# A change to a kernel

A Trainium2 kernel in raw Bass. Each change is traced through the code before it is run; then its result is given, and at the end why.

## The inputs

From the reference program:

~~~python
kernel_name = 'mk_prb_d1_jaxref_r4_495c89'
~~~

The reference program's inputs, by name, type and shape:

~~~text
L0_attn_x: float32 [4, 1024, 512]
L0_attn_log_decay: float32 [16]
L0_attn_Wq: float32 [512, 512]
L0_attn_Wk: float32 [512, 512]
L0_attn_Wv: float32 [512, 512]
L0_attn_Wo: float32 [512, 512]
L0_attn_Wg1: float32 [512, 32]
L0_attn_Wg2: float32 [32, 512]
L0_attn_norm_w: float32 [512]
L0_ffn_Wg: float32 [512, 8]
L0_ffn_w1: float32 [8, 512, 2048]
L0_ffn_w2: float32 [8, 2048, 512]
~~~

## The kernel

This version passes the check below. Parts that the changes do not touch are left out, as marked.

~~~python
from contextlib import ExitStack
import concourse.bass as bass
import numpy as np
from concourse import mybir
F32 = mybir.dt.float32
F32R = mybir.dt.float32r
BF16 = mybir.dt.bfloat16
I32 = mybir.dt.int32
U32 = mybir.dt.uint32
ALU = mybir.AluOpType
ACT = mybir.ActivationFunctionType
AX = mybir.AxisListType
P = 128
BATCH, SEQ, D = 4, 1024, 512
TOKENS = BATCH * SEQ
TILES = TOKENS // P
CHUNKS = SEQ // P
DT = D // P
HEADS, HD = 16, 32
HPG = P // HD
GROUPS = HEADS // HPG
TPG = 4
GT = TPG * P
SUPERS = TILES // TPG
ATTN_UNITS = SUPERS * GROUPS
WSET = ("q", "k", "v", "o")
EPS = 1e-5
EXPERTS, TOP, FF = 8, 2, 2048
CAP = -(-5 * TOKENS * TOP // (4 * EXPERTS))
SLOT_TILES = CAP // P
FT = FF // P
FPC = 4
FCHUNKS = FT // FPC
BLOCKS = [4, 1, 1, 4]
LAST = len(BLOCKS) - 1
SPARES = LAST - 1
MAIN = (BLOCKS[0] + BLOCKS[LAST]) * P
FIRST = [sum(BLOCKS[:j]) for j in range(len(BLOCKS))]
COLUMN = [0, MAIN // P, MAIN // P + 1, BLOCKS[0]]
BY_ACT = [(n + 1) // 2 for n in BLOCKS]
BY_DVE = [n // 2 for n in BLOCKS]
REC = 2 + EXPERTS
PAD_ROWS = max(BLOCKS) * P
DROPPED = 2 * EXPERTS * CAP
UNITS = 8
UNITS_PER_EXPERT = 2 * FT
WEIGHT_UNITS = 4 * DT
def build(nc, x, log_decay, wq, wk, wv, wo, wg1, wg2, norm_w, w_route, w1, w2, out):
    assert sum(BLOCKS) * P == CAP and CAP % P == 0 and set(BLOCKS[1:LAST]) == {1}
    xn_dram = nc.dram_tensor("xn_rows", (TOKENS, D), F32, kind="Internal").ap()
    table = nc.dram_tensor("slot_table", (EXPERTS * CAP, REC), F32, kind="Internal").ap()
# ... lines 52 to 56 left out
    with ExitStack() as ctx:
        attention_only, experts_only = ExitStack(), ExitStack()
        def sb(name, shape, dt=F32, where=ctx):
            return where.enter_context(nc.sbuf_tensor(name, shape, dt))
        def sem(name):
            return ctx.enter_context(nc.semaphore(name))
# ... lines 63 to 71 left out
        def asb(name, shape, dt=F32):
            return sb(name, shape, dt, attention_only)
# ... lines 74 to 84 left out
        ld_row = asb("ld_row", [P, HEADS])
        ld_col = asb("ld_col", [P, GROUPS])
# ... lines 87 to 91 left out
        before = asb("before", [P, P], BF16)
# ... lines 93 to 107 left out
        update = asb("update", [P, TPG, P])
# ... lines 109 to 149 left out
        def esb(name, shape, dt=F32):
            return sb(name, shape, dt, experts_only)
        w1_hi, w1_lo, w2_hi, w2_lo = ([None] * FCHUNKS for _ in range(4))
        def ffn_chunk(c):
            for name, parts in (("w1_hi", w1_hi), ("w1_lo", w1_lo), ("w2_hi", w2_hi), ("w2_lo", w2_lo)):
                parts[c] = esb(f"{name}{c}", [P, FPC, D], F32R)
# ... lines 156 to 164 left out
        raw = esb("raw_weights", [P, UNITS, D])
        y = esb("y", [P, max(BLOCKS), D])
        experts_only.close()
        banks = [ctx.enter_context(nc.psum_tensor(f"bank{i}", [P, D], F32)) for i in range(8)]
        proj, sc, o_bank, t_bank = banks[0:2], banks[2:6], banks[6], banks[7]
        y_bank, xt_bank, h_bank = [banks[0], banks[1], banks[6], banks[7]], banks[2:4], banks[4:6]
        xn_bank = [sc[0], sc[1], proj[0], proj[1]]
        last_out_bank = [proj[0], proj[1], t_bank, o_bank]
        LOGITS, COUNTS = slice(0, TPG * EXPERTS), slice(TPG * EXPERTS, (2 * TPG + 1) * EXPERTS)
        names = """decays_loaded small_loaded norm_col_halved consts_made tables_made tables_masked decay_made carry_zero diff_ready
            xn_ready xn_turned xnT_hi_made xnT_lo_made var_ready rstd_ready
            q_projected k_projected v_projected small_projected gate_projected
            q_ready k_ready v_ready g1_hi_made g1_lo_made tanh_ready
            qd_ready kdT_ready kd_turned kd_ready scored masked updated states_ready attended
            gated_ready gated_turned squared mean_sq_ready head_scale_ready normed_ready
            oT_hi_made oT_lo_made out_projected y_ready
            logits_copied logits_turned logits_read takes_ready counted counts_read slots_ready routed
            attn_w_hi attn_w_lo small_hi small_lo
            table_init pads_init dve_step
# ... lines 184 to 188 left out
        S = {n: sem(n) for n in names}
# ... lines 190 to 199 left out
        def wait(eng, *pairs):
            for s, v in pairs:
                if v > 0:
                    eng.wait_ge(S[s] if isinstance(s, str) else s, v)
        def expert_blocks(eng, e, main, spare, skipped):
            wait(eng, ("spare_known", 1))
            used = [eng.value_load(spare_used[0:1, i, e:e + 1], min_val=0, max_val=1) for i in range(SPARES)]
            main(0)
            for i in range(SPARES):
                with eng.If(used[i] > 0):
                    spare(1 + i)
                with eng.Else():
                    for name, count in skipped:
                        eng.sem_inc(S[f"{name}{1 + i}"], count)
            main(LAST)
        def turns(j, follows):
            if j == 0:
                tiles = [(i, nj) for nj in range(1, LAST + 1) for i in range(BLOCKS[nj])]
                return dict(zip(range(3, FT, 2), tiles))
            if j == LAST and follows:
                return dict(zip(range(4, FT, 3), [(i, 0) for i in range(BLOCKS[0])]))
            return {}
        def main_added(counts, e, j):
            return (counts[0] + counts[LAST]) * e + (counts[0] if j else 0)
        def main_count(e, j):
            return 2 * FT * e + (FT if j else 0)
        def evicted(e, j):
            done = [("y_by_act", main_added(BY_ACT, e, j)), ("y_by_dve", main_added(BY_DVE, e, j))]
            return done + [(f"spare_y_by_act{k}", e + (0 < k < j)) for k in range(1, LAST)]
        def split_units(j, f, follows):
            if j == 0 and f < 8:
                return [(0, 8 + 3 * f + i) for i in range(3)]
            if j == LAST and follows and 5 <= f < 13:
                return [(1, f - 5)]
            return []
        def unit_parts(u):
            c, i = u // 8, u % 8
            hi, lo = (w1_hi, w1_lo) if i < FPC else (w2_hi, w2_lo)
            return hi[c][:, i % FPC, :], lo[c][:, i % FPC, :]
        def unit_source(e, u):
            c, i = u // 8, u % 8
            if i < FPC:
                return w1[e, i * P:(i + 1) * P, c * D:(c + 1) * D]
            first = (c * FPC + i % FPC) * P
            return w2[e, first:first + P, :]
        def decay_cols(table_row):
            return table_row.unsqueeze(1).to_broadcast([P, TPG, P])
        def by_chunk(ap):
            return ap.rearrange("p (c s) -> p c s", c=TPG)
        @block.sync
        def _(sp):
            def load_x(t):
                if t >= TPG:
                    wait(sp, ("xn_ready", t - TPG + 1))
                sp.dma_start(x_in[:, t % TPG, :], x_rows[t * P:(t + 1) * P, :]).then_inc(x_in_loaded[t % TPG], 16)
            def store_xn(t):
                sp.wait_ge(S["xn_ready"], t + 1)
                sp.dma_start(xn_dram[t * P:(t + 1) * P, :], xn[:, t % TPG, :]).then_inc(xn_stored[t % TPG], 16)
            def load_residual(t):
                wait(sp, ("y_ready", t - TPG + 1))
                sp.dma_start(x_res[:, t % TPG, :], x_rows[t * P:(t + 1) * P, :]).then_inc(x_res_loaded[t % TPG], 16)
            def store_y(t):
                sp.wait_ge(S["y_ready"], t + 1)
                sp.dma_start(out[t * P:(t + 1) * P, :], y_attn[:, t % 2, :]).then_inc(y_stored[t % 2], 16)
            def load_weights(u):
                if u >= UNITS:
                    wait(sp, ("attn_w_lo", u - UNITS + 1))
                w = (wq, wk, wv, wo)[u // DT]
                sp.dma_start(attn_raw[:, u % UNITS, :], w[u % DT * P:(u % DT + 1) * P, :]).then_inc(attn_raw_loaded[u % UNITS], 16)
            for t in range(TPG):
                load_x(t)
            for u in range(UNITS):
                load_weights(u)
            sp.dma_start(small_raw[:, :, 0:HD], wg1.rearrange("(t p) n -> p t n", p=P)).then_inc(S["small_loaded"], 16)
            sp.dma_start(small_raw[:, :, HD:], w_route.rearrange("(t p) n -> p t n", p=P)).then_inc(S["small_loaded"], 16)
            for i in range(HPG):
                sp.dma_start(g2_raw[i * HD:(i + 1) * HD, :], wg2).then_inc(S["small_loaded"], 16)
            sp.dma_start(norm_col[:, :], norm_w.rearrange("(t p) -> p t", p=P),
                         allow_slow_non_contiguous=True).then_inc(S["small_loaded"], 16)
            for t in range(TPG):
                store_xn(t)
# ... lines 281 to 284 left out
            def load_unit(e, u):
                wait(sp, ("ffn_lo", UNITS_PER_EXPERT * e + u - UNITS + 1))
                sp.dma_start(raw[:, u % UNITS, :], unit_source(e, u)).then_inc(raw_loaded[u % UNITS], 16)
            for u in range(ATTN_UNITS):
                g, i = u // GROUPS, u % GROUPS
                if i == 0:
# ... lines 291 to 295 left out
                    if g == SUPERS - 1:
                        sp.wait_ge(S["xn_turned"], TILES)
                        for s in xn_stored:
                            sp.wait_ge(s, 16 * SUPERS)
                        for n in range(UNITS):
                            load_unit(0, n)
# ... lines 302 to 340 left out
        def _(pool):
            g_ = nc.gpsimd
            made = [0]
            def const(instruction):
                made[0] += 1
                instruction.then_inc(S["consts_made"], 1)
                pool.wait_ge(S["consts_made"], made[0])
            const(g_.iota(cols_past[:, :], pattern=[[1, P]], base=1, channel_multiplier=0,
                          allow_small_or_imprecise_dtypes=True))
# ... lines 350 to 352 left out
                          allow_small_or_imprecise_dtypes=True))
            const(g_.memset(minus_half[:, :], -0.5))
            const(g_.memset(ident[:, :], 0.0))
            const(g_.affine_select(out=ident[:, :], in_=ident[:, :], compare_op=ALU.not_equal, fill=1.0,
                                   base=0, pattern=[[-1, P]], channel_multiplier=1))
            def norm_scale(pair):
                j = pair % 2 * 2
                pool.wait_ge(S["var_ready"], pair + 1)
                g_.tensor_tensor(rstd[:, j:j + 2], var_eps[:, j:j + 2], minus_half[:, 0:2], ALU.pow).then_inc(S["rstd_ready"], 1)
            norm_scale(0)
            const(g_.memset(ones_f[:, :], 1.0))
            const(g_.memset(ones[:, :], 1.0))
            const(g_.iota(expert_no[:, :], pattern=[[1, EXPERTS]], base=0, channel_multiplier=0,
                          allow_small_or_imprecise_dtypes=True))
            norm_scale(1)
            const(g_.affine_select(out=before[:, :], in_=ones_f[:, :], compare_op=ALU.is_gt, fill=0.0,
                                   base=0, pattern=[[1, P]], channel_multiplier=-1))
            blocks = same_head[:, :].rearrange("p (h e) -> p h e", e=HD)
            const(g_.affine_select(out=blocks, in_=ones_f[:, :].rearrange("p (h e) -> p h e", e=HD),
# ... lines 372 to 379 left out
            def decayed_k(u):
                pool.wait_ge(S["k_ready"], u + 1)
                pool.wait_ge(S["decay_made"], 1)
                wait(pool, ("kd_turned", u))
                g_.tensor_tensor(by_chunk(kdT[:, :]), by_chunk(kT[:, :]), decay_cols(k_decay[:, u % GROUPS, :]),
                                 ALU.mult).then_inc(S["kdT_ready"], 1)
            def decayed_q(u):
                pool.wait_ge(S["q_ready"], u + 1)
                pool.wait_ge(S["decay_made"], 1)
                wait(pool, ("attended", u))
                g_.tensor_tensor(by_chunk(qdT[:, :]), by_chunk(qT[:, :]), decay_cols(q_decay[:, u % GROUPS, :]),
                                 ALU.mult).then_inc(S["qd_ready"], 1)
            def mask_tables(first, behind):
                pool.wait_ge(S["tables_made"], behind)
                g_.affine_select(out=intra_decay[:, first:behind, :], in_=intra_decay[:, first:behind, :],
                                 compare_op=ALU.is_ge, fill=0.0, base=0, pattern=[[0, behind - first], [1, P]],
                                 channel_multiplier=-1).then_inc(S["tables_masked"], 1)
            mask_tables(0, HPG)
            decayed_k(0)
            decayed_q(0)
            const(g_.memset(slot_rec[:, :, :], 0.0))
            for j, n in enumerate(BLOCKS):
                const(g_.iota(slot_rec[:, COLUMN[j]:COLUMN[j] + n, 0:1].rearrange("p j o -> p (j o)"),
                              pattern=[[P, n]], base=TOKENS, channel_multiplier=1,
                              allow_small_or_imprecise_dtypes=True))
            unused = slot_rec[:, :, :].rearrange("p j r -> p (j r)")
            parts = [(0, by_expert[:, 0:MAIN, :].rearrange("e (p j) r -> p e (j r)", p=P))]
            for i in range(SPARES):
# ... lines 408 to 416 left out
            def route(g, t, i):
                pool.wait_ge(S["slots_ready"], g + 1)
                pool.wait_ge(S["table_init"], 16 * (1 + SPARES))
                pool.indirect_dma_start(table[:, :], bass.IndirectOffsetOnAxis(ap=slot_no[:, t, i:i + 1], axis=0),
                                        record[:, t, i, :], None, bounds_check=EXPERTS * CAP - 1,
                                        oob_is_err=False).then_inc(S["routed"], 16)
            def head_scales(u):
                pool.wait_ge(S["mean_sq_ready"], u + 1)
                g_.tensor_tensor(head_scale[:, :], mean_sq[:, :], minus_half[:, :], ALU.pow).then_inc(S["head_scale_ready"], 1)
            def first_gathers():
                pool.wait_ge(S["gather_rows_ready"], 1)
                for s in xn_stored:
                    pool.wait_ge(s, 16 * SUPERS)
                for i in range(BLOCKS[0]):
                    pool.indirect_dma_start(y[:, i, :], None, xn_dram[:, :],
                                            bass.IndirectOffsetOnAxis(ap=gather_row[:, COLUMN[0] + i:COLUMN[0] + i + 1], axis=0),
                                            bounds_check=TOKENS - 1, oob_is_err=False).then_inc(first_gathered[i], 16)
            for u in range(ATTN_UNITS):
                g, i = u // GROUPS, u % GROUPS
                if u > 0:
                    head_scales(u - 1)
                else:
                    mask_tables(HPG, HEADS)
                if i == 0:
                    for t in range(2):
                        for r in range(TOP):
                            route(g, t, r)
                if u < ATTN_UNITS - 1:
                    decayed_k(u + 1)
                    decayed_q(u + 1)
                if i == 0:
                    for t in range(2, TPG):
                        for r in range(TOP):
                            route(g, t, r)
                    if g == 0:
                        norm_scale(2)
                    if g < SUPERS - 1:
                        norm_scale(2 * (g + 1) + 1)
                if i == GROUPS - 1 and g < SUPERS - 2:
                    norm_scale(2 * (g + 2))
                if u == ATTN_UNITS - 2:
                    first_gathers()
            def gather(e, j, only=None):
                for i in range(BLOCKS[j]) if only is None else only:
                    nth, col = FIRST[j] + i, COLUMN[j] + i
                    if e > 0 or nth >= BLOCKS[0] + 2:
                        wait(pool, ("x_turned", SLOT_TILES * e + nth - 1))
                    pool.indirect_dma_start(xg[:, nth % 2, :], None, xn_dram[:, :],
                                            bass.IndirectOffsetOnAxis(ap=gather_row[:, col:col + 1], axis=0),
                                            bounds_check=TOKENS - 1, oob_is_err=False).then_inc(x_gathered[nth % 2], 16)
            def scatter(e, j):
                for i in range(BLOCKS[j]):
                    if 0 < j < LAST:
                        pool.wait_ge(S[f"spare_y_by_act{j}"], e + 1)
                    else:
                        written = main_added(BY_DVE if i % 2 else BY_ACT, e, j) + i // 2 + 1
                        wait(pool, ("y_by_dve" if i % 2 else "y_by_act", written))
                    col = COLUMN[j] + i
                    pool.indirect_dma_start(out[:, :], bass.IndirectOffsetOnAxis(ap=add_row[:, col:col + 1], axis=0),
                                            y[:, i, :], None, compute_op=ALU.add).then_inc(y_added[i], 16)
            def confirm(e, j):
                for i in range(BLOCKS[j]):
                    uses = [sum(n > i for n in BLOCKS[:k]) for k in (j + 1, len(BLOCKS))]
                    wait(pool, (y_added[i], 16 * uses[1] * e + 16 * uses[0]))
                pool.sem_inc(S["adds_over"], 1)
            head_scales(ATTN_UNITS - 1)
            for s in y_stored:
                pool.wait_ge(s, 16 * TILES // 2)
            pool.wait_ge(S["pads_init"], 16)
            for e in range(EXPERTS):
                for j in range(1, LAST + 1):
                    gather(e, j)
                pool.wait_ge(S["add_rows_ready"], e + 1)
                for j in range(LAST):
                    scatter(e, j)
                    if j < LAST - 1:
                        confirm(e, j)
                if e < EXPERTS - 1:
                    pool.wait_ge(S["gather_rows_ready"], e + 2)
                    gather(e + 1, 0, (0, 1))
                confirm(e, LAST - 1)
                if e < EXPERTS - 1:
                    gather(e + 1, 0, (2, 3))
                scatter(e, LAST)
                confirm(e, LAST)
        @block.scalar
        def _(act):
            a = nc.scalar
            act.dma_start(ld_row[:, :], log_decay.partition_broadcast(P)).then_inc(S["decays_loaded"], 16)
            ld_groups = log_decay.rearrange("(g h) -> h g", h=HPG)
            for h in range(HPG):
                act.dma_start(ld_col[h * HD:(h + 1) * HD, :],
                              ld_groups[h, :].partition_broadcast(HD),
                              allow_slow_non_contiguous=True).then_inc(S["decays_loaded"], 16)
            act.wait_ge(S["decays_loaded"], 16 * (1 + HPG))
            act.wait_ge(S["consts_made"], 2)
            for i in range(GROUPS):
                a.activation(k_decay[:, i, :], cols_left[:, :], ACT.Exp, scale=ld_col[:, i:i + 1])
                a.activation(q_decay[:, i, :], cols_past[:, :], ACT.Exp, scale=ld_col[:, i:i + 1])
            a.activation(chunk_decay[:, :], ld_col[:, :], ACT.Exp, scale=float(P)).then_inc(S["decay_made"], 1)
            def decay_tables(heads):
                act.wait_ge(S["diff_ready"], 1)
                for h in heads:
                    a.activation(intra_decay[:, h, :], diff[:, :], ACT.Exp, scale=ld_row[:, h:h + 1]).then_inc(S["tables_made"], 1)
            decay_tables(range(HPG))
            def xnT_high(t):
                j = t % TPG
                act.wait_ge(S["xn_turned"], t + 1)
                wait(act, ("k_projected", GROUPS * (t // TPG)))
                a.copy(xnT_hi[:, :, j * P:(j + 1) * P],
                       xn_bank[j][:, :].rearrange("p (t c) -> p t c", t=DT)).then_inc(S["xnT_hi_made"], 1)
            def weights_high(n):
                if n == "o":
                    act.wait_ge(S["norm_col_halved"], 1)
                for t in range(DT):
                    u = WSET.index(n) * DT + t
                    act.wait_ge(attn_raw_loaded[u % UNITS], 16 * (u // UNITS + 1))
                    scale = norm_col[:, t:t + 1] if n == "o" else 1.0
                    a.activation(w_hi[n][:, t, :], attn_raw[:, u % UNITS, :], ACT.Copy, scale=scale).then_inc(S["attn_w_hi"], 1)
            def silu_q(u):
                act.wait_ge(S["q_projected"], u + 1)
                wait(act, ("qd_ready", u))
                a.activation(qT[:, :], proj[0][:, :], ACT.Silu).then_inc(S["q_ready"], 1)
            def silu_k(u):
                act.wait_ge(S["k_projected"], u + 1)
                wait(act, ("kdT_ready", u))
                a.activation(kT[:, :], proj[1][:, :], ACT.Silu).then_inc(S["k_ready"], 1)
            def silu_v(t):
                act.wait_ge(S["v_projected"], t + 1)
                a.activation(v[:, t % TPG, :], proj[1 - t % 2][:, :], ACT.Silu).then_inc(S["v_ready"], 1)
            def gate_high(g):
                act.wait_ge(S["small_projected"], g + 1)
                a.copy(g1T_parts[0:HD, :], proj[0][0:HD, :])
                a.copy(g1T_parts[HD:2 * HD, :], proj[0][0:HD, :]).then_inc(S["g1_hi_made"], 1)
                a.copy(logitsT[HD:, :], proj[0][HD:HD + EXPERTS, :]).then_inc(S["logits_copied"], 1)
            def split_high(e, u):
                act.wait_ge(raw_loaded[u % UNITS], 16 * (FPC * e + u // UNITS + 1))
                if e == 0 and u == 0:
                    act.wait_ge(S["v_projected"], TILES)
                if e == 0 and u == FPC:
                    act.wait_ge(S["q_projected"], ATTN_UNITS)
                if e == 0 and u == UNITS:
                    act.wait_ge(S["y_ready"], TILES)
                    for s in y_stored:
                        act.wait_ge(s, 16 * TILES // 2)
                a.copy(unit_parts(u)[0], raw[:, u % UNITS, :]).then_inc(S["ffn_hi"], 1)
            def oT_high(u):
                act.wait_ge(S["normed_ready"], u + 1)
                act.wait_ge(S["attn_w_lo"], WEIGHT_UNITS)
                wait(act, ("out_projected", TPG * (u // GROUPS)))
                a.copy(oT_hi[:, u % GROUPS, :], normed[:, :]).then_inc(S["oT_hi_made"], 1)
            def square(u):
                act.wait_ge(S["gated_turned"], u + 1)
                a.activation(squares[:, :], turned[:, :], ACT.Square).then_inc(S["squared"], 1)
            for t in range(TPG):
                xnT_high(t)
            weights_high("q")
            weights_high("k")
            act.wait_ge(S["small_loaded"], 16 * 7)
            a.copy(small_hi[:, :, :], small_raw[:, :, :]).then_inc(S["small_hi"], 1)
            a.copy(g2_hi[:, :], g2_raw[:, :]).then_inc(S["small_hi"], 1)
            silu_q(0)
            silu_k(0)
            weights_high("v")
            gate_high(0)
            for t in range(TPG):
                silu_v(t)
            def turned_high(m, j, i):
                act.wait_ge(S["x_turned"], m + 1)
                a.copy(xT_hi[j][:, :, i * P:(i + 1) * P],
                       xt_bank[(FIRST[j] + i) % 2][:, :].rearrange("p (t c) -> p t c", t=DT)).then_inc(S["xT_hi_made"], 1)
            for u in range(ATTN_UNITS):
                g, i = u // GROUPS, u % GROUPS
                act.wait_ge(S["kd_turned"], u + 1)
                a.copy(kd[:, :, :], by_chunk(t_bank[:, :])).then_inc(S["kd_ready"], 1)
                act.wait_ge(S["gate_projected"], u + 1)
                wait(act, ("gated_ready", u))
                a.activation(tanh_g[:, :], proj[1][:, :], ACT.Tanh, scale=0.5).then_inc(S["tanh_ready"], 1)
                if u > 0:
                    square(u - 1)
                if u == 0:
                    decay_tables(range(HPG, HEADS))
                if u < ATTN_UNITS - 1:
                    silu_q(u + 1)
                    silu_k(u + 1)
                if u == 0:
                    weights_high("o")
                if u > 0:
                    oT_high(u - 1)
                if i == 2 and g < SUPERS - 1:
                    for j in range(TPG):
                        xnT_high(TPG * (g + 1) + j)
                if i == GROUPS - 1 and g < SUPERS - 1:
                    gate_high(g + 1)
                    for j in range(TPG):
                        silu_v(TPG * (g + 1) + j)
                if u == ATTN_UNITS - GROUPS:
                    for n in range(FPC):
                        split_high(0, n)
                if u == ATTN_UNITS - 2:
                    for n in range(FPC, UNITS):
                        split_high(0, n)
# ... lines 619 to 623 left out
            def expert(e, follows):
                def rows_out(j):
                    for i in range(0, BLOCKS[j], 2):
                        col = COLUMN[j] + i
                        done = (f"spare_y_done{j}", e + 1) if 0 < j < LAST else ("y_done", main_added(BLOCKS, e, j) + i + 1)
                        act.wait_ge(S["add_rows_ready"], e + 1)
                        wait(act, done, ("adds_over", len(BLOCKS) * e + j))
                        a.activation(y[:, i, :], y_bank[i][:, :], ACT.Copy, scale=slot_gate[:, col:col + 1]
                                     ).then_inc(S[f"spare_y_by_act{j}" if 0 < j < LAST else "y_by_act"], 1)
                def main(j):
                    n, turn = BLOCKS[j], turns(j, follows)
# ... lines 635 to 647 left out
                def spare(j):
                    for c in range(FCHUNKS + 1):
                        if c < FCHUNKS:
                            act.wait_ge(S[f"spare_h_done{j}"], FCHUNKS * e + c + 1)
                            a.activation(xg[:, c % 2, :], h_bank[c % 2][:, :], ACT.Relu).then_inc(S[f"spare_h_ready{j}"], 1)
                        if c > 0:
                            wait(act, (f"spare_turned{j}", FCHUNKS * e + c))
                            a.copy(h_hi[(c - 1) % 2][:, :], xt_bank[(c - 1) % 2][:, :]).then_inc(S[f"spare_hi_made{j}"], 1)
                    rows_out(j)
# ... lines 657 to 660 left out
        def _(dve):
            v_ = nc.vector
            steps = [0]
            def step(instruction):
                steps[0] += 1
                instruction.then_inc(S["dve_step"], 1)
                dve.wait_ge(S["dve_step"], steps[0])
            def norm_pair(pair):
                j = pair % 2 * 2
                for i in (j, j + 1):
                    dve.wait_ge(x_in_loaded[i], 16 * (pair // 2 + 1))
                    last = v_.bn_stats(stats[:, i, :], x_in[:, i, :])
                step(last)
                v_.bn_aggr(moments[:, j, :], stats[:, j, :])
                step(v_.bn_aggr(moments[:, j + 1, :], stats[:, j + 1, :]))
                v_.tensor_scalar(var_eps[:, j:j + 2], moments[:, j:j + 2, 1], EPS, None, ALU.add).then_inc(S["var_ready"], 1)
            def normalise(t):
                j = t % TPG
                dve.wait_ge(S["rstd_ready"], t // 2 + 1)
                wait(dve, (xn_stored[j], 16 * (t // TPG)), ("xn_turned", t - TPG + 1))
                v_.tensor_scalar(xn[:, j, :], x_in[:, j, :], moments[:, j, 0:1], rstd[:, j:j + 1],
                                 ALU.subtract, ALU.mult).then_inc(S["xn_ready"], 1)
            def xnT_low(t):
                j = t % TPG
                cols = slice(j * P, (j + 1) * P)
                dve.wait_ge(S["xnT_hi_made"], t + 1)
                v_.tensor_tensor(xnT_lo[:, :, cols], xn_bank[j][:, :].rearrange("p (t c) -> p t c", t=DT),
                                 xnT_hi[:, :, cols].bitcast(F32), ALU.subtract).then_inc(S["xnT_lo_made"], 1)
            def weights_low(n):
                for t in range(DT):
                    u = WSET.index(n) * DT + t
                    dve.wait_ge(S["attn_w_hi"], u + 1)
                    hi = w_hi[n][:, t, :].bitcast(F32)
                    if n == "o":
                        ins = v_.scalar_tensor_tensor(w_lo[n][:, t, :], attn_raw[:, u % UNITS, :], norm_col[:, t:t + 1], hi,
                                                      ALU.mult, ALU.subtract)
                    else:
                        ins = v_.tensor_tensor(w_lo[n][:, t, :], attn_raw[:, u % UNITS, :], hi, ALU.subtract)
                    ins.then_inc(S["attn_w_lo"], 1)
            def gate_low(g):
                dve.wait_ge(S["g1_hi_made"], g + 1)
                hi = g1T_parts[0:HD, :].bitcast(F32)
                v_.tensor_tensor(g1T_parts[2 * HD:3 * HD, :], proj[0][0:HD, :], hi, ALU.subtract)
                v_.tensor_tensor(g1T_parts[3 * HD:, :], proj[0][0:HD, :], hi, ALU.subtract).then_inc(S["g1_lo_made"], 1)
            def mask(u, rs):
                dve.wait_ge(S["scored"], u + 1)
                dve.wait_ge(S["tables_masked"], 1 if u == 0 else 2)
                for r in rs:
                    v_.tensor_tensor(by_chunk(scores[:, r, :]), by_chunk(sc[r][:, :]),
                                     decay_cols(intra_decay[:, u % GROUPS * HPG + r, :]), ALU.mult).then_inc(S["masked"], 1)
            def mean_square(u):
                dve.wait_ge(S["squared"], u + 1)
                step(v_.tensor_reduce(sum_sq[:, :], squares[:, :].rearrange("p (b e) -> p b e", e=HD), AX.X, ALU.add))
                v_.tensor_scalar(mean_sq[:, :], sum_sq[:, :], 1.0 / (4 * HD), EPS, ALU.mult, ALU.add).then_inc(S["mean_sq_ready"], 1)
            def read_logits(g):
                dve.wait_ge(S["logits_turned"], g + 1)
                v_.tensor_copy(logits[:, :, :].rearrange("p t e -> p (t e)"), o_bank[:, LOGITS]).then_inc(S["logits_read"], 1)
            def choose(g):
                dve.wait_ge(S["logits_read"], g + 1)
                dve.wait_ge(S["consts_made"], 12 + TPG * TOP)
                wait(dve, ("routed", 16 * TOP * TPG * g))
                for t in range(TPG):
# ... lines 723 to 737 left out
            def read_counts(g):
                dve.wait_ge(S["counted"], g + 1)
                dve.wait_ge(S["carry_zero"], 1)
                counts = o_bank[:, COUNTS].rearrange("p (t e) -> p t e", e=EXPERTS)
                step(v_.tensor_tensor(place_of[:, :, :], counts[:, 0:TPG, :],
                                      taken[:, :].unsqueeze(1).to_broadcast([P, TPG, EXPERTS]), ALU.add))
                v_.tensor_tensor(taken[:, :], counts[:, TPG, :], taken[:, :], ALU.add).then_inc(S["counts_read"], 1)
            def give_slots(g):
                step(v_.tensor_tensor(place_sel[:, :, :, :], chosen[:, :, :, :],
                                      place_of[:, :, :].unsqueeze(2).to_broadcast([P, TPG, TOP, EXPERTS]), ALU.mult))
                step(v_.tensor_reduce(place[:, :, :], place_sel[:, :, :, :], AX.X, ALU.add))
                v_.tensor_scalar(over[:, :, :], place[:, :, :], float(CAP), float(DROPPED), ALU.is_ge, ALU.mult)
                step(v_.scalar_tensor_tensor(slot_f[:, :, :], chosen_no[:, :, :], float(CAP), place[:, :, :], ALU.mult, ALU.add))
                v_.tensor_tensor(slot_no[:, :, :], slot_f[:, :, :], over[:, :, :], ALU.add).then_inc(S["slots_ready"], 1)
            def states(u):
# ... lines 753 to 755 left out
                dve.wait_ge(S["updated"], u + 1)
                dve.wait_ge(S["decay_made"], 1)
                dve.wait_ge(S["consts_made"], 12)
                step(v_.tensor_tensor(update[:, 0:n, :], by_chunk(t_bank[:, :])[:, 0:n, :],
                                      same_head[:, :].unsqueeze(1).to_broadcast([P, n, P]), ALU.mult))
# ... lines 761 to 769 left out
            def gate_output(u):
                dve.wait_ge(S["attended"], u + 1)
                dve.wait_ge(S["tanh_ready"], u + 1)
                v_.scalar_tensor_tensor(gated[:, :], tanh_g[:, :], 1.0, o_bank[:, :], ALU.add, ALU.mult).then_inc(S["gated_ready"], 1)
                dve.wait_ge(S["gated_ready"], u + 1)
                v_.transpose(turned[:, :], gated[:, :]).then_inc(S["gated_turned"], 1)
            def scale_heads(u):
                dve.wait_ge(S["head_scale_ready"], u + 1)
                step(v_.tensor_tensor(squares[:, :].rearrange("p (b e) -> p b e", e=HD),
                                      turned[:, :].rearrange("p (b e) -> p b e", e=HD),
                                      head_scale[:, :].unsqueeze(2).to_broadcast([P, TPG * HPG, HD]), ALU.mult))
                v_.transpose(normed[:, :], squares[:, :]).then_inc(S["normed_ready"], 1)
            def oT_low(u):
                dve.wait_ge(S["oT_hi_made"], u + 1)
                v_.tensor_tensor(oT_lo[:, u % GROUPS, :], normed[:, :], oT_hi[:, u % GROUPS, :].bitcast(F32),
                                 ALU.subtract).then_inc(S["oT_lo_made"], 1)
            def add_residual(t, bank):
                wait(dve, ("out_projected", t + 1), (x_res_loaded[t % TPG], 16 * (t // TPG + 1)),
                     (y_stored[t % 2], 16 * (t // 2)), ("pads_init", 16))
                v_.tensor_tensor(y_attn[:, t % 2, :], bank[:, :], x_res[:, t % TPG, :], ALU.add).then_inc(S["y_ready"], 1)
            def split_low(e, u):
                dve.wait_ge(S["ffn_hi"], UNITS_PER_EXPERT * e + u + 1)
                hi, lo = unit_parts(u)
                v_.tensor_tensor(lo, raw[:, u % UNITS, :], hi.bitcast(F32), ALU.subtract).then_inc(S["ffn_lo"], 1)
            def gather_rows(e):
                dve.wait_ge(S["rec_loaded"], 32 * (e + 1))
                v_.tensor_scalar(gather_row[:, :], slot_rec[:, :, 0], float(TOKENS - 1), None, ALU.min).then_inc(S["gather_rows_ready"], 1)
            def turned_low(m, j, i):
                dve.wait_ge(S["xT_hi_made"], m + 1)
                part = slice(i * P, (i + 1) * P)
                v_.tensor_tensor(xT_lo[j][:, :, part], xt_bank[(FIRST[j] + i) % 2][:, :].rearrange("p (t c) -> p t c", t=DT),
                                 xT_hi[j][:, :, part].bitcast(F32), ALU.subtract).then_inc(S["xT_lo_made"], 1)
            dve.wait_ge(S["consts_made"], 3)
            v_.tensor_scalar(diff[:, :], diff[:, :], 0.0, None, ALU.max).then_inc(S["diff_ready"], 1)
            v_.memset(taken[:, :], 0.0).then_inc(S["carry_zero"], 1)
            norm_pair(0)
            norm_pair(1)
            for t in range(TPG):
                normalise(t)
            for t in range(TPG):
                xnT_low(t)
            weights_low("q")
            weights_low("k")
            dve.wait_ge(S["small_hi"], 2)
            v_.tensor_tensor(small_lo[:, :, :], small_raw[:, :, :], small_hi[:, :, :].bitcast(F32), ALU.subtract).then_inc(S["small_lo"], 1)
            for i in range(HPG):
                rows = slice(i * HD, (i + 1) * HD)
                hi = g2_hi[rows, :].bitcast(F32)
# ... lines 818 to 821 left out
                ins.then_inc(S["small_lo"], 1)
            v_.tensor_scalar(norm_col[:, :], norm_col[:, :], 0.5, None, ALU.mult).then_inc(S["norm_col_halved"], 1)
            weights_low("v")
            gate_low(0)
            read_logits(0)
            choose(0)
            for u in range(ATTN_UNITS):
# ... lines 829 to 831 left out
                    mean_square(u - 1)
                if i == 0:
                    read_counts(g)
                states(u)
                if i == 0:
                    give_slots(g)
                    if g == SUPERS - 1:
                        v_.tensor_scalar(spare_used[:, 0, :], taken[0:1, :], float(MAIN), None, ALU.is_gt)
                        v_.tensor_scalar(spare_used[:, 1, :], taken[0:1, :], float(MAIN + P), None, ALU.is_gt).then_inc(S["spare_known"], 1)
                if u > 0:
                    scale_heads(u - 1)
                    oT_low(u - 1)
                if i == 2 and g < SUPERS - 1:
                    for j in range(TPG):
                        xnT_low(TPG * (g + 1) + j)
                gate_output(u)
                if u == 0:
                    weights_low("o")
                    norm_pair(2)
                if i == 0:
                    if g > 0:
                        add_residual(TPG * (g - 1), proj[0])
                    if g < SUPERS - 1:
                        norm_pair(2 * (g + 1) + 1)
                    if g == 0:
                        normalise(TPG)
                        normalise(TPG + 1)
                    if g > 0:
                        for j in range(1, TPG):
                            add_residual(TPG * (g - 1) + j, proj[j % 2])
                    if g < SUPERS - 1:
                        normalise(TPG * (g + 1) + 2)
                        normalise(TPG * (g + 1) + 3)
                if i == GROUPS - 1 and g < SUPERS - 1:
                    gate_low(g + 1)
                    if g < SUPERS - 2:
                        norm_pair(2 * (g + 2))
                        normalise(TPG * (g + 2))
                        normalise(TPG * (g + 2) + 1)
                    read_logits(g + 1)
                    choose(g + 1)
                if u == ATTN_UNITS - GROUPS:
                    for n in range(FPC):
# ... lines 875 to 915 left out
                def spare(j):
                    for c in range(FCHUNKS):
                        dve.wait_ge(S[f"spare_hi_made{j}"], FCHUNKS * e + c + 1)
                        v_.tensor_tensor(h_lo[c % 2][:, :], xt_bank[c % 2][:, :], h_hi[c % 2][:, :].bitcast(F32),
                                         ALU.subtract).then_inc(S[f"spare_lo_made{j}"], 1)
# ... lines 921 to 924 left out
        def _(pe):
            mm = nc.tensor.matmul
            def product(dest, left, right, k_tiles=1, at=lambda ap, t: ap, at_r=None, between=lambda i: None):
                at_r = at_r or at
                passes = [(0, 0), (0, 1), (1, 0)]
                n = k_tiles * len(passes)
                i = 0
                for t in range(k_tiles):
                    for l, r in passes:
                        last = mm(dest, at(left[l], t), at_r(right[r], t), start=(i == 0), stop=(i == n - 1))
                        i += 1
                        between(i)
                return last
            def turn(dest, source, tiles):
                for t in range(tiles):
                    last = nc.tensor.transpose(dest[:, t * P:(t + 1) * P], source[:, t * P:(t + 1) * P], ident[:, :])
                return last
            slab = lambda ap, t: ap[:, t, :]
            xnT, small, oT = (xnT_hi, xnT_lo), (small_hi, small_lo), (oT_hi, oT_lo)
            def project(n, u, bank, done, between=lambda i: None):
                cols = slice(u % GROUPS * P, (u % GROUPS + 1) * P)
                product(bank[:, :], (w_hi[n], w_lo[n]), xnT, DT, lambda ap, t: ap[:, t, cols], slab,
                        between).then_inc(S[done], 1)
            def project_v(t, between=lambda i: None):
                cols = slice(t % TPG * P, (t % TPG + 1) * P)
                product(proj[1 - t % 2][:, :], xnT, (w_hi["v"], w_lo["v"]), DT, lambda ap, s: ap[:, s, cols], slab,
                        between).then_inc(S["v_projected"], 1)
            def project_small():
                product(proj[0][0:HD + EXPERTS, :], small, xnT, DT, slab).then_inc(S["small_projected"], 1)
            def weights_arrive(n):
                first = WSET.index(n) * DT
                pe.wait_ge(S["attn_w_lo"], first + 1)
                return lambda i: wait(pe, ("attn_w_lo", first + i // 3 + 1)) if i % 3 == 0 and i < 3 * DT else None
            def turn_xn(g, bank_free=lambda j: None):
                for j in range(TPG):
                    pe.wait_ge(S["xn_ready"], TPG * g + j + 1)
                    bank_free(j)
                    turn(xn_bank[j], xn[:, j, :], DT).then_inc(S["xn_turned"], 1)
            def score(u):
                pe.wait_ge(S["q_ready"], u + 1)
                pe.wait_ge(S["k_ready"], u + 1)
                wait(pe, ("masked", HPG * u))
                if u % GROUPS == GROUPS - 1 and u < ATTN_UNITS - 1:
                    pe.wait_ge(S["xnT_lo_made"], TPG * (u // GROUPS + 1) + 2)
                for c in range(TPG):
                    part = slice(c * P, (c + 1) * P)
                    for r in range(HPG):
                        rows = slice(r * HD, (r + 1) * HD)
                        last = mm(sc[r][:, part], kT[rows, part], qT[rows, part], start=True, stop=True)
                last.then_inc(S["scored"], 1)
            def turn_logits(g):
                pe.wait_ge(S["logits_copied"], g + 1)
                wait(pe, ("gated_ready", GROUPS * g))
                rows = slice(HD, HD + EXPERTS)
                for j in range(TPG):
                    first = LOGITS.start + j * EXPERTS
                    last = nc.tensor.transpose(o_bank[:, first:first + EXPERTS], logitsT[rows, j * P:(j + 1) * P], ident[rows, rows])
                last.then_inc(S["logits_turned"], 1)
# ... lines 983 to 994 left out
            def turn_kd(u):
                pe.wait_ge(S["kdT_ready"], u + 1)
                wait(pe, ("states_ready", u))
                turn(t_bank, kdT, TPG).then_inc(S["kd_turned"], 1)
            def project_gate(u):
                cols = slice(u % GROUPS * P, (u % GROUPS + 1) * P)
                mm(proj[1][:, :], g2_parts[:, cols], g1T_parts[:, :], start=True, stop=True).then_inc(S["gate_projected"], 1)
            def update_states(u):
                g, i = u // GROUPS, u % GROUPS
                pe.wait_ge(S["kd_ready"], u + 1)
                pe.wait_ge(S["v_ready"], TPG * (g + 1))
                for c in range(TPG if g % 2 == 0 else TPG - 1):
                    last = mm(t_bank[:, c * P:(c + 1) * P], kd[:, c, :], v[:, c, i * P:(i + 1) * P], start=True, stop=True)
                last.then_inc(S["updated"], 1)
            def attend(u):
# ... lines 1010 to 1019 left out
                for c in range(first, TPG):
                    part = slice(c * P, (c + 1) * P)
                    mm(o_bank[:, part], before_chunk[c], qdT[:, part], start=(c == first), stop=False, skip_group_check=True)
                pe.wait_ge(S["masked"], HPG * (u + 1))
                for c in range(TPG):
                    part = slice(c * P, (c + 1) * P)
# ... lines 1026 to 1030 left out
            def project_out(j, bank, ks, start, stop, last_ready=None):
                part = slice(j * P, (j + 1) * P)
                for t in ks:
                    if t == GROUPS - 1 and last_ready:
                        wait(pe, ("oT_lo_made", last_ready))
                    for l, r in ((0, 0), (0, 1), (1, 0)):
                        last = mm(bank[:, :], oT[l][:, t, part], (w_hi["o"], w_lo["o"])[r][:, t, :],
                                  start=(start and t == ks[0] and l == r == 0), stop=(stop and t == ks[-1] and l == 1))
                if stop:
                    last.then_inc(S["out_projected"], 1)
            def turn_gathered(m, uses, j, i):
                slot = (FIRST[j] + i) % 2
                wait(pe, (x_gathered[slot], 16 * (uses - BLOCKS[0] // 2)), ("xT_lo_made", m - 1))
                turn(xt_bank[slot], xg[:, slot, :], DT).then_inc(S["x_turned"], 1)
            def turn_first(i):
                pe.wait_ge(first_gathered[i], 16)
                wait(pe, ("xT_lo_made", i - 1))
                turn(xt_bank[i % 2], y[:, i, :], DT).then_inc(S["x_turned"], 1)
            pe.wait_ge(S["consts_made"], 6)
            turn_xn(0)
            pe.wait_ge(S["xnT_lo_made"], TPG)
            project("q", 0, proj[0], "q_projected", weights_arrive("q"))
            project("k", 0, proj[1], "k_projected", weights_arrive("k"))
            pe.wait_ge(S["small_lo"], 1 + HPG)
            pe.wait_ge(S["q_ready"], 1)
            project_small()
# ... lines 1057 to 1134 left out
            def finish_out():
                pe.wait_ge(S["oT_lo_made"], ATTN_UNITS)
                for j in range(TPG):
                    project_out(j, last_out_bank[j], (GROUPS - 1,), False, True)
            def expert(e, follows):
                def banks_read(j):
                    if e == j == 0:
                        pe.wait_ge(S["y_ready"], TILES)
                    wait(pe, *evicted(e, j))
# ... lines 1144 to 1147 left out
                    def up(f):
                        if j == 0 and f % FPC == 0:
                            pe.wait_ge(S["ffn_lo"], UNITS_PER_EXPERT * e + 8 * (f // FPC) + FPC)
                        c = f // FPC
                        cols = slice(f % FPC * P, (f % FPC + 1) * P)
                        product(h_bank[f % 2][:, 0:n * P], (w1_hi[c], w1_lo[c]), xT, DT,
                                lambda ap, t: ap[:, t, cols], lambda ap, t: ap[:, t, :]).then_inc(S["h_done"], 1)
# ... lines 1155 to 1204 left out
_INS = ["L0_attn_x", "L0_attn_log_decay", "L0_attn_Wq", "L0_attn_Wk", "L0_attn_Wv", "L0_attn_Wo", "L0_attn_Wg1",
        "L0_attn_Wg2", "L0_attn_norm_w", "L0_ffn_Wg", "L0_ffn_w1", "L0_ffn_w2"]
def kernel(**inputs):
# ... lines 1208 to 1212 left out
    for name in _INS:
        a = np.ascontiguousarray(inputs[name])
        arrays[f"in_{name}"] = a
        args.append(nc.dram_tensor(f"in_{name}", a.shape, _mybir.dt.from_np(a.dtype), kind="ExternalInput").ap())
    args.append(nc.dram_tensor("out_rows", (TOKENS + PAD_ROWS, D), F32, kind="ExternalOutput").ap())
# ... lines 1218 to 1221 left out
~~~

## The check

Each version is built for the chip and then run in the instruction-level simulator with its race detector on. The run must end, and the outputs must be finite and agree with the reference within bounds. A version can fail by a data race, a semaphore race, a deadlock, NaN or inf, wrong values, a read of memory that it has not written, or a refusal by the build. The simulator fills memory that was never written with NaN and refuses most reads of bytes that still belong to an earlier tile.

## Change 1, to the kernel above

~~~diff
--- before.py
+++ after.py
@@ -171,7 +171,7 @@
         xn_bank = [sc[0], sc[1], proj[0], proj[1]]
         last_out_bank = [proj[0], proj[1], t_bank, o_bank]
         LOGITS, COUNTS = slice(0, TPG * EXPERTS), slice(TPG * EXPERTS, (2 * TPG + 1) * EXPERTS)
-        names = """decays_loaded small_loaded norm_col_halved consts_made tables_made tables_masked decay_made carry_zero diff_ready
+        names = """decays_loaded decay_cols_made small_loaded norm_col_halved consts_made tables_made tables_masked decay_made carry_zero diff_ready
             xn_ready xn_turned xnT_hi_made xnT_lo_made var_ready rstd_ready
             q_projected k_projected v_projected small_projected gate_projected
             q_ready k_ready v_ready g1_hi_made g1_lo_made tanh_ready
@@ -395,6 +395,7 @@
                                  compare_op=ALU.is_ge, fill=0.0, base=0, pattern=[[0, behind - first], [1, P]],
                                  channel_multiplier=-1).then_inc(S["tables_masked"], 1)
             mask_tables(0, HPG)
+            mask_tables(HPG, HEADS)
             decayed_k(0)
             decayed_q(0)
             const(g_.memset(slot_rec[:, :, :], 0.0))
@@ -435,22 +436,21 @@
                 g, i = u // GROUPS, u % GROUPS
                 if u > 0:
                     head_scales(u - 1)
-                else:
-                    mask_tables(HPG, HEADS)
-                if i == 0:
+                if i == 0 and g > 0:
                     for t in range(2):
                         for r in range(TOP):
                             route(g, t, r)
                 if u < ATTN_UNITS - 1:
                     decayed_k(u + 1)
                     decayed_q(u + 1)
+                if g == i == 0:
+                    norm_scale(2)
+                    norm_scale(3)
                 if i == 0:
-                    for t in range(2, TPG):
+                    for t in range(2 if g > 0 else 0, TPG):
                         for r in range(TOP):
                             route(g, t, r)
-                    if g == 0:
-                        norm_scale(2)
-                    if g < SUPERS - 1:
+                    if 0 < g < SUPERS - 1:
                         norm_scale(2 * (g + 1) + 1)
                 if i == GROUPS - 1 and g < SUPERS - 2:
                     norm_scale(2 * (g + 2))
@@ -503,12 +503,7 @@
         def _(act):
             a = nc.scalar
             act.dma_start(ld_row[:, :], log_decay.partition_broadcast(P)).then_inc(S["decays_loaded"], 16)
-            ld_groups = log_decay.rearrange("(g h) -> h g", h=HPG)
-            for h in range(HPG):
-                act.dma_start(ld_col[h * HD:(h + 1) * HD, :],
-                              ld_groups[h, :].partition_broadcast(HD),
-                              allow_slow_non_contiguous=True).then_inc(S["decays_loaded"], 16)
-            act.wait_ge(S["decays_loaded"], 16 * (1 + HPG))
+            act.wait_ge(S["decay_cols_made"], HPG)
             act.wait_ge(S["consts_made"], 2)
             for i in range(GROUPS):
                 a.activation(k_decay[:, i, :], cols_left[:, :], ACT.Exp, scale=ld_col[:, i:i + 1])
@@ -568,16 +563,20 @@
             def square(u):
                 act.wait_ge(S["gated_turned"], u + 1)
                 a.activation(squares[:, :], turned[:, :], ACT.Square).then_inc(S["squared"], 1)
-            for t in range(TPG):
-                xnT_high(t)
+            decay_tables(range(HPG, 2 * HPG))
+            xnT_high(0)
+            xnT_high(1)
+            decay_tables(range(2 * HPG, HEADS))
+            xnT_high(2)
+            xnT_high(3)
             weights_high("q")
             weights_high("k")
             act.wait_ge(S["small_loaded"], 16 * 7)
             a.copy(small_hi[:, :, :], small_raw[:, :, :]).then_inc(S["small_hi"], 1)
             a.copy(g2_hi[:, :], g2_raw[:, :]).then_inc(S["small_hi"], 1)
             silu_q(0)
+            weights_high("v")
             silu_k(0)
-            weights_high("v")
             gate_high(0)
             for t in range(TPG):
                 silu_v(t)
@@ -594,18 +593,16 @@
                 a.activation(tanh_g[:, :], proj[1][:, :], ACT.Tanh, scale=0.5).then_inc(S["tanh_ready"], 1)
                 if u > 0:
                     square(u - 1)
-                if u == 0:
-                    decay_tables(range(HPG, HEADS))
                 if u < ATTN_UNITS - 1:
                     silu_q(u + 1)
                     silu_k(u + 1)
                 if u == 0:
                     weights_high("o")
-                if u > 0:
-                    oT_high(u - 1)
                 if i == 2 and g < SUPERS - 1:
                     for j in range(TPG):
                         xnT_high(TPG * (g + 1) + j)
+                if u > 0:
+                    oT_high(u - 1)
                 if i == GROUPS - 1 and g < SUPERS - 1:
                     gate_high(g + 1)
                     for j in range(TPG):
@@ -802,10 +799,17 @@
             dve.wait_ge(S["consts_made"], 3)
             v_.tensor_scalar(diff[:, :], diff[:, :], 0.0, None, ALU.max).then_inc(S["diff_ready"], 1)
             v_.memset(taken[:, :], 0.0).then_inc(S["carry_zero"], 1)
+            dve.wait_ge(S["decays_loaded"], 16)
+            for h in range(HPG):
+                rows = slice(h * HD, (h + 1) * HD)
+                heads = ld_row[rows, :].rearrange("p (g h) -> p h g", h=HPG)
+                v_.tensor_copy(ld_col[rows, :], heads[:, h, :]).then_inc(S["decay_cols_made"], 1)
             norm_pair(0)
+            normalise(0)
+            normalise(1)
             norm_pair(1)
-            for t in range(TPG):
-                normalise(t)
+            normalise(2)
+            normalise(3)
             for t in range(TPG):
                 xnT_low(t)
             weights_low("q")
@@ -838,12 +842,12 @@
                     if g == SUPERS - 1:
                         v_.tensor_scalar(spare_used[:, 0, :], taken[0:1, :], float(MAIN), None, ALU.is_gt)
                         v_.tensor_scalar(spare_used[:, 1, :], taken[0:1, :], float(MAIN + P), None, ALU.is_gt).then_inc(S["spare_known"], 1)
+                if i == 2 and g < SUPERS - 1:
+                    for j in range(TPG):
+                        xnT_low(TPG * (g + 1) + j)
                 if u > 0:
                     scale_heads(u - 1)
                     oT_low(u - 1)
-                if i == 2 and g < SUPERS - 1:
-                    for j in range(TPG):
-                        xnT_low(TPG * (g + 1) + j)
                 gate_output(u)
                 if u == 0:
                     weights_low("o")
@@ -853,15 +857,15 @@
                         add_residual(TPG * (g - 1), proj[0])
                     if g < SUPERS - 1:
                         norm_pair(2 * (g + 1) + 1)
-                    if g == 0:
-                        normalise(TPG)
-                        normalise(TPG + 1)
                     if g > 0:
                         for j in range(1, TPG):
                             add_residual(TPG * (g - 1) + j, proj[j % 2])
-                    if g < SUPERS - 1:
+                    if 0 < g < SUPERS - 1:
                         normalise(TPG * (g + 1) + 2)
                         normalise(TPG * (g + 1) + 3)
+                if u == 1:
+                    for t in range(TPG, 2 * TPG):
+                        normalise(t)
                 if i == GROUPS - 1 and g < SUPERS - 1:
                     gate_low(g + 1)
                     if g < SUPERS - 2:
~~~

### Trace

1. Hunks in order.
- Names: adds `decay_cols_made`.
- Pool prologue: `mask_tables(HPG, HEADS)` now precedes `decayed_k(0)`; touches `intra_decay`, `tables_made`, `tables_masked`.
- Pool loop: at u=0 all 8 routes follow `decayed_k(1)`, `decayed_q(1)`, `norm_scale(2)`, `norm_scale(3)`.
- ACT prologue: four `ld_col` DMAs and the wait for `decays_loaded` 80 go; a wait for `decay_cols_made` 4 comes.
- ACT: tables for heads 4..7 and 8..15 are interleaved with `xnT_high(0..3)`; `weights_high("v")` precedes `silu_k(0)`.
- ACT loop: the u=0 tables go; at i==2 `xnT_high` precedes `oT_high`.
- DVE prologue: copies `ld_row` into `ld_col`; `normalise(0)`, `normalise(1)` run before `norm_pair(1)`.
- DVE loop: at i==2 `xnT_low` precedes `scale_heads`/`oT_low`; tiles 4..7 are normalised at u==1.

2. Does `ld_col` get the same contents? Before, `"(g h) -> h g"` put `log_decay[4g+h]` in rows 32h..32h+31, column g. Now `ld_row[rows, :]` as `"p (g h) -> p h g"` with `[:, h, :]` reads elements h, h+4, h+8, h+12. For h=3 these are 3, 7, 11, 15, on rows 96..127. Output and input share start partitions 0/32/64/96, both are SBUF fp32, and there is one tensor input, so the Vector quadrant hang condition (two SBUF inputs in different quadrants) cannot arise. Shapes are [32, 4] on both sides.

3. Who orders `ld_row` and `ld_col`? The DMA adds 16 to `decays_loaded`, and it is the only increment printed for that semaphore now. DVE waits `decays_loaded` 16, which the Trainium skill's DMA page gives as the full completion count. Four copies each add 1; ACT waits for 4, the total, so all four are complete. ACT's direct reads of `ld_row` in `decay_tables` come after that same wait, hence after the DMA through DVE. ACT issues the DMA before it waits, so no cycle forms there.

4. Can the tables and the first transposes block each other? Pool runs iotas, the `ident` steps (six consts by PE's `consts_made` 6), then `norm_scale(0)` on `var_ready` 1. DVE gives `var_ready` 1 in `norm_pair(0)` and then waits for `rstd_ready` 1 in `normalise(0)`; `t // 2 + 1` is also 1 for tile 1. Pool goes on to `norm_scale(1)`, which waits for `var_ready` 2, given by `norm_pair(1)` after those two normalisations. Then `normalise(2)` needs `rstd_ready` 2. No loop.

5. Pool now stops at `tables_made` 16 before `decayed_k(0)`. ACT's increments are 4, then 8 before `xnT_high(0)`, then 16 after `xnT_high(1)`. That last part needs `xn_turned` 2, which needs `xn_ready` 1 and 2 and `consts_made` 6. None needs Pool beyond `norm_scale(0)`. The first mask waits for 4 and writes heads 0..3 while ACT may be writing 4..7: disjoint columns. The second waits for 16, so all its heads are written. DVE still waits for `tables_masked` 1 at u=0 (heads 0..3) and 2 later, both increments from Pool.

6. Moments, variance and rstd slots: pair 0 uses columns 0..1 and pair 1 uses 2..3, so `norm_pair(1)` after `normalise(1)` overwrites nothing live. `step` still covers the stats and aggregation reads. Pair 2 rewrites columns 0..1 at u=0, after `normalise(1)` on DVE and after DVE saw `rstd_ready` 1, so Pool's read of `var_eps` is over. Pair 3 is covered likewise by `rstd_ready` 2.

7. Does moving `weights_high("v")` ahead of `silu_k(0)` stall? Units 8..11 reuse raw slots 0..3; their loads wait for `attn_w_lo` 1..4, from `weights_low("q")`, which needs only `attn_w_hi` 1..4. DVE then goes through k, small and `norm_col` to `weights_low("v")` without needing `k_ready`. Pool's `decayed_k(0)` simply waits longer.

8. A lost ordering: `attn_w_hi` 9, and so `attn_w_lo` 9, used to follow `silu_k(0)`. `project_v(0)` writes `proj[1 - t % 2]`, that is `proj[1]`, the bank `silu_k(0)` reads. Is that write still after the read? The printed prologue waits for `q_ready` 1 before `project_small` reuses `proj[0]`, while the wait before `project_v(0)` lies in the left-out lines after it. `score(u)` has `pe.wait_ge(S["k_ready"], u + 1)`, but its call place is left out too. The question remains open; no printed line shows the wait missing.

9. Pool at u=0: `decayed_k(1)` needs `k_ready` 2 and `kd_turned` 1; `decayed_q(1)` needs `q_ready` 2 and `attended` 1. Then `norm_scale(2)` and `norm_scale(3)` need `var_ready` 3 and 4, given by `norm_pair(2)` and `norm_pair(3)`, both on DVE at u=0 after `weights_low("o")`. Those need `attn_w_hi` 16 from ACT after `silu_k(1)`, which asks for `kdT_ready` 1, already given. Routes then need `slots_ready` 1, from `give_slots(0)` earlier still. The first nonzero `routed` wait is `choose(1)` at u=3, for 128 = 8 routes of 16. `head_scales(0)` follows the routes; DVE's `scale_heads(0)` at u=1 waits for it, and everything the routes need was done at u=0.

10. Pair coverage on Pool: 0, 1; 2, 3 at u=0; odd 5..15 for g=1..6 (`0 < g < SUPERS - 1`, with 7 = SUPERS-1); even 4..14 for g=0..5. Each occurs once, in the order 2, 3, 4, 5, ..., matching DVE's `norm_pair` order. Tiles: 4..7 at u=1, 8 and 9 at u=3, 10 and 11 at u=4, ending at 30 and 31 for g=6. None is lost or doubled.

11. Could late `xn_ready` 5..8 trap PE? `turn_xn(1)` writes `sc[0]`, which holds scores of u=2 until masked. A mask of u=2 is on DVE; that its call sits at u=2, ahead of `mean_square`, is in left-out lines. ACT reads these transposes only after `silu_k(3)`, and `score(3)` asks for `xnT_lo_made` 6, which places the turn between the u=2 scores and `score(3)`. DVE reaches `normalise(4..7)` after `gate_output(1)`, which needs `attended` 2. Nothing printed asks for tile 4 before that.

12. At i==2: `xnT_low(4)` waits for `xnT_hi_made` 5; ACT's `xnT_high(4)` needs `xn_turned` 5 and `k_projected` 4. ACT's preceding `square(1)` needs `gated_turned` 2, given at DVE u=1. `silu_q(3)` needs `qd_ready` 3, Pool's work at u=1. Neither needs `oT_low(1)`. Last such trip, u=26: `xnT_low(28..31)` has the same shape.

13. Does the swap break buffers? `squares` is written by `square(1)`, rewritten by `scale_heads(1)`, then by `square(2)` only after `gated_turned` 3, given after both. `turned` is rewritten in `gate_output(2)`, still behind `scale_heads(1)`. `normed` stays guarded by `oT_hi_made`. `project_out` waits only for its last slice, but `gate_output(3)` still comes after `oT_low(2)`, so that implied order survives.

14. Weighing: the new operand path, semaphore counts and pair order all hold. The riskiest new access is ACT's read of DVE-written `ld_col`, closed by `act.wait_ge(S["decay_cols_made"], HPG)`. The remaining risk is step 8: a possible race on `proj[1]` if the unseen PE lines leaned on the weight order. The forecast is a pass.

Verdict before the run: it passes the check (chance of passing: 80 in 100).

### Result

The version passed the check. It also gave the right result on a Trainium2 chip.

## Why change 1 passed

A near version failed with a data race:

~~~text
RaceCondition: Serialization hazard (Pool instruction with Q7 core 0 reading SBUF partitions 32-47 then Pool instruction with Q7 core 2 reading SBUF partitions 32-47): the earlier instruction is Pool instruction #13 and engine Pool is only synchronized with Pool instructions through #11 when the current instruction issues; two Q7 cores both reading, or both writing, the same 16 SBUF partitions at the same time can corrupt data and hang the Pool engine (seen on trn2 hardware). Make the Pool engine wait for the earlier instruction's completion before it issues the current one.
Earlier instruction:
[cut]
~~~

From that version to this one:

~~~diff
--- before.py
+++ after.py
@@ -360,8 +360,4 @@
                 pool.wait_ge(S["var_ready"], pair + 1)
                 g_.tensor_tensor(rstd[:, j:j + 2], var_eps[:, j:j + 2], minus_half[:, 0:2], ALU.pow).then_inc(S["rstd_ready"], 1)
-            for h in range(HPG):
-                pool.wait_ge(S["decays_loaded"], 16)
-                heads = ld_row[h * HD:(h + 1) * HD, :].rearrange("p (g h) -> p h g", h=HPG)
-                g_.tensor_copy(ld_col[h * HD:(h + 1) * HD, :], heads[:, h, :]).then_inc(S["decay_cols_made"], 1)
             norm_scale(0)
             const(g_.memset(ones_f[:, :], 1.0))
@@ -804,4 +800,9 @@
             v_.tensor_scalar(diff[:, :], diff[:, :], 0.0, None, ALU.max).then_inc(S["diff_ready"], 1)
             v_.memset(taken[:, :], 0.0).then_inc(S["carry_zero"], 1)
+            dve.wait_ge(S["decays_loaded"], 16)
+            for h in range(HPG):
+                rows = slice(h * HD, (h + 1) * HD)
+                heads = ld_row[rows, :].rearrange("p (g h) -> p h g", h=HPG)
+                v_.tensor_copy(ld_col[rows, :], heads[:, h, :]).then_inc(S["decay_cols_made"], 1)
             norm_pair(0)
             normalise(0)
~~~

The easiest place to break is the rebuilding of `ld_col` in four 32-partition slices. DVE waits `dve.wait_ge(S["decays_loaded"], 16)`, copies each slice with one SBUF input, and ACT waits `act.wait_ge(S["decay_cols_made"], HPG)`, the total of four increments. With one tensor input, no copy can start the quadrant hang that the Trainium skill describes for two SBUF inputs of VectorE.

The near version made the same copies on Pool, just before `norm_scale(0)`. The message says that core 0 of instruction #13 reads partitions 32-47 and that core 2 of a later one reads them too, with Pool synchronized only through #11. The pair is not named. Likely #13 is the copy for h=1, which starts at partition 32, and the later one is the full-width `tensor_tensor` of `norm_scale(0)`. Waits on `decays_loaded` and `var_ready` do not show that a Pool copy has completed, and Pool never waited for `decay_cols_made`.

The deciding rule comes from the message: two Q7 cores may not both read the same 16 partitions unless Pool has waited for the earlier instruction. The Trainium skill adds that consecutive Pool instructions are no barrier between cores. Moving the copies to DVE removes the sliced instructions from Pool. This version also gave the right result on the chip.

The trace in hindsight. The forecast was right. Steps 2 and 3 decided it: the slices hold the right heads, and 16, then 4, are full totals. Step 4 showed that DVE's early `normalise(0)` forms no cycle with Pool. 

Step 8 left open whether `project_v(0)` can overwrite `proj[1]` before `silu_k(0)` has read it. The pass settles that the checker found no race there, but the protecting line is not printed. Step 11 rested partly on the left-out `mask` call. The trace did not consider how Pool's cores divide a sliced operand, the hazard that choosing DVE avoids.

To carry over. When small copies on partition slices are placed on Pool next to full-width Pool work, count each instruction's Q7 cores from its start partition and look for a wait on the earlier one's completion. When they sit on VectorE instead, check the input count and start quadrants, and that the consumer waits for all the slices.
